# A change to a kernel

A Trainium2 kernel in raw Bass. Each change is traced through the code before it is run; then its result is given, and at the end why.

## The inputs

The reference program's inputs, by name, type and shape:

~~~text
L0_attn_x: float32 [8, 1024, 512]
L0_attn_Wq: float32 [512, 512]
L0_attn_bq: float32 [512]
L0_attn_Wk: float32 [512, 512]
L0_attn_bk: float32 [512]
L0_attn_Wv: float32 [512, 512]
L0_attn_bv: float32 [512]
L0_attn_Wo: float32 [512, 512]
L0_attn_bo: float32 [512]
L0_ffn_fast_b: float32 [16, 16]
L0_ffn_w_fc: float32 [2048, 512]
L0_ffn_w_proj: float32 [512, 2048]
L0_ffn_u: float32 [2048, 16]
L0_ffn_v: float32 [16, 512]
L0_ffn_gate: float32 []
~~~

## The kernel

This version passes the check below. Parts that the changes do not touch are left out, as marked.

~~~python
from contextlib import ExitStack
import concourse.bass as bass
from concourse import mybir
P = 128
BATCH, SEQ, D = 8, 1024, 512
HEADS, HD = 16, 32
HIDDEN, RANK = 2048, 16
WINDOW = 256
STEP = 256
TILES = STEP // P
PER_SEQ = SEQ // STEP
NSTEP = BATCH * PER_SEQ
KD = D // P
KH = HIDDEN // P
GROUP = P // HD
NGROUP = HEADS // GROUP
SLOTS = NGROUP * TILES * GROUP
NKC = WINDOW // P + 1
WIN = NKC * P
RING = 2 * STEP
ST = 3 * HD
HALF = GROUP * TILES // 2
KAPPA = 2.0 ** 15
QK_BITS = 11
LR = 6 * RANK
EXP_LN_SET = "natural_log_exp_and_others"
EPS = 1e-5
XS = 2.0 ** 11
NEG = -1e38
F32, F16, BF16, U32 = mybir.dt.float32, mybir.dt.float16, mybir.dt.bfloat16, mybir.dt.uint32
ALU, ACT, AX = mybir.AluOpType, mybir.ActivationFunctionType, mybir.AxisListType
NAT_SLOT, XT_SLOT = {22: 0}, {39: 0}
A_STATS, STAT_OUT, STAT_IN = {36: 0, 38: 1}, {41: 0}, {44: 0}
A_NORM, A_SPLIT = {46: 0, 48: 1}, {50: 0, 52: 1}
QK_SLOT = {25: (0, 0), 29: (0, 1), 31: (1, 0), 33: (1, 1), 39: (2, 0), 41: (2, 1), 47: (3, 0), 49: (3, 1)}
V_SLOT = {35: (0, 0), 37: (0, 1), 43: (1, 0), 45: (1, 1)}
STACK_SLOT = {21: 0, 29: 1, 37: 2, 44: 3}
XR_SLOT = {19: 0, 20: 1}
WO_SLOT = {18: (0, 0), 19: (0, 1), 21: (1, 0), 23: (1, 1)}
Y_NORM, B_STATS, B_NORM = {23: 0, 27: 1}, {26: 0, 30: 1}, {28: 0, 32: 1}
Z_SLOT = {40: 0}
FF1_SLOT = {44 + 2 * m: m for m in range(8)}
FF2_PIECES = 4
FF2_SLOT = {59: (0, 0), 60: (0, 1), 62: (0, 2), 64: (0, 3), 66: (1, 0), 68: (1, 1), 70: (1, 2), 74: (1, 3)}
PIECES = 8
QK_EARLY = ({25: (0, 0), 26: (0, 1), 27: (1, 0), 28: (1, 1), 29: (2, 0), 30: (2, 1), 64: (3, 0), 65: (3, 1)},
            {39: (0, 0), 40: (0, 1), 41: (1, 0), 42: (1, 1), 43: (2, 0), 44: (2, 1), 45: (3, 0), 46: (3, 1)})
V_EARLY = ({66: (0, 0), 67: (0, 1), 68: (1, 0), 69: (1, 1)}, {47: (0, 0), 48: (0, 1), 49: (1, 0), 50: (1, 1)})
FIRST_STACK = {35: 0, 37: 1, 39: 2, 75: 3}
SECOND_X, VALUE_SCALE, WO_SCALE = 24, 25, 62
PIECE_SLOT = {34: 0, 60: 1, 66: 2, 73: 3, 80: 4, 87: 5, 95: 6, 103: 7}
PIECE_LOAD = {75: 4, 82: 5, 89: 6, 96: 7}
CONST_SLOT = {86: 0, 89: 1, 91: 2, 92: 3, 93: 4, 94: 5, 113: 6, 115: 7}
BEGIN, DRAIN = -2, 3
LAG_EXP, LAG_PARTS, LAG_SHIFT, LAG_PLACE = 1, 2, 4, 5
LAG_T, LAG_TEXP, LAG_MASK, LAG_PV, LAG_OT_HI, LAG_OT_LO = 12, 13, 14, 16, 17, 18
def need(eng, sem, value):
    if isinstance(value, int) and value <= 0:
        return
    eng.wait_ge(sem, value)
def settled_wait(eng, consts, sem, value):
    if not isinstance(value, int):
        value = eng.to_reg(value)
    eng.wait_ge(consts, 1)
    eng.wait_ge(sem, value)
class Iteration:
    def __init__(self, t, p):
        self.t, self.p = t, p
    def has(self, k):
        return not isinstance(self.t, int) or 0 <= self.t + k < NSTEP
    def step(self, k):
        return self.t + k, (self.p + k) % PER_SEQ
def run_iterations(eng, body):
    for t in range(BEGIN, NSTEP + DRAIN):
        body(Iteration(t, t % PER_SEQ))
def due(it, table, slot, lag, base, early=None, late=0):
    for back in range(3):
        if it.has(base - back):
            t, p = it.step(base - back)
            at = slot - lag + back * SLOTS
            entry = early[t].get(at - late) if early and t < 2 else table.get(at)
            if entry is not None:
                yield t, p, entry
def prologue(it, table, slot, lag):
    entry = table.get((it.t - BEGIN) * SLOTS + slot - lag)
    if entry is not None:
        yield entry
def lagged(it, slot, lag):
    j = slot - lag
    back = 0 if j >= 0 else 1
    return (it.has(-back), *it.step(-back), j + back * SLOTS)
def block_of(j):
    return j // (TILES * GROUP), j // GROUP % TILES, j % GROUP
def tile_of(p, i):
    hg, half, r = i // (2 * GROUP), i // GROUP % 2, i % GROUP
    if p:
        return hg, half, r, i
    return (hg, half, r, hg * GROUP + r) if half else None
def tiles_before(t, p):
    return t * 28 - (0, 12, 8, 4)[p]
def tiles_through(t, p, hg):
    if isinstance(t, int) and t < 0:
        return 0
    return tiles_before(t, p) + tile_of(p, 2 * GROUP * hg + 2 * GROUP - 1)[3] + 1
def group_of(tile):
    seq, n = divmod(tile, 112)
    p, n = (0, 2 * n) if n < 16 else (1 + (n - 16) // 32, (n - 16) % 32)
    return (seq * PER_SEQ + p) * NGROUP + n // (2 * GROUP)
def key_chunks(p, qc):
    c = p * TILES + qc
    return [(i, c - NKC + 1 + i) for i in range(NKC) if c - NKC + 1 + i >= 0]
def steps(nc, A, W, out):
    with ExitStack() as ctx:
        def sb(name, shape, dt):
# ... lines 115 to 142 left out
        x1 = sb("x1", [P, 2, TILES, D], F32)
        x2T = sb("x2T", [P, 2, KD, STEP], F16)
        z_h, z_m, z6 = (sb(n, [LR, STEP], BF16) for n in ("z_h", "z_m", "z6"))
        z_r = sb("z_r", [LR, STEP], F32)
        r32, sq32 = sb("r32", [P, 2, 2 * STEP], F32), sb("sq32", [P, 2, 2 * STEP], F32)
        r2 = sb("r2", [P, 2, KH, STEP], F16)
        yc = yb
        lnst = sb("lnst", [P, 4, 6], F32)
        lnmv = sb("lnmv", [P, 4, 2], F32)
        lnve = sb("lnve", [P, 4, 1], F32)
        lnrs = sb("lnrs", [P, 4, 2], F32)
        rows_hop = nc.dram_tensor("rows_hop", (2, STEP, 2), F32, kind="Internal").ap()
        x2_hop = nc.dram_tensor("x2_hop", (2, TILES, P, D), F32, kind="Internal").ap()
        qk_hop = nc.dram_tensor("qk_hop", (NGROUP, P, 4 * STEP), F16, kind="Internal").ap()
        Sb = [bank("S0"), bank("S1")]
        Tb, Ob = bank("Tb"), bank("Ob")
        Fb = [bank("F0"), bank("F1")]
        Ab, Cb = bank("Ab"), bank("Cb")
        t1w = W["t1"][:].rearrange("p m k n -> p (m k n)").bitcast(F32)
        t2w = W["t2"][:].rearrange("p a b -> p (a b)").bitcast(F32)
        w_raw = [b[:, h * 4 * D:(h + 1) * 4 * D] for b in (t1w, t2w) for h in range(2)]
        r2w = r2[:].rearrange("p a m n -> p (a m n)")
        PTw = PT[:].rearrange("p t b n -> p (t b n)")
        r2_raw = [r2w.bitcast(F32)[:, h * 4 * D:(h + 1) * 4 * D] for h in range(2)]
        f_raw = [PTw[:, 0:4 * D], PTw[:, 4 * D:8 * D], r2_raw[0], r2_raw[1], r2_raw[0], r2_raw[1], r2_raw[0], r2_raw[1]]
        f_junk = V[:, 6:8].rearrange("p c d -> p (c d)").bitcast(F16)
        f_masks = [b[:].rearrange("p a n -> p (a n)").bitcast(F16).rearrange("p (h w n) -> p h w n", h=2, w=2)[:, h]
                   for b in (sq32, r32) for h in range(2)]
        u_stack = V[:, 4:6].rearrange("p c d -> p (c d)").bitcast(BF16).rearrange("p (m c) -> p m c", m=KH)
        def carve(tile, widths):
            flat, at, out = tile, 0, []
            for w in widths:
                out.append(flat[:, at:at + w])
                at += w
            return out
        u_in, u_sc, u_r, u_part, vp, vsq, idb, idn = carve(
            x1[:].rearrange("p a i d -> p (a i d)"),
            (KH * RANK, KH * RANK, KH * RANK, 3 * KH * RANK // 2, KD * LR, KD * RANK, P // 2, P // 2))
        idb, idn = idb.bitcast(BF16), idn.bitcast(F16)
        u_in, u_sc, u_r = (b.rearrange("p (m r) -> p m r", m=KH) for b in (u_in, u_sc, u_r))
        u_part = u_part.bitcast(BF16).rearrange("p (g m r) -> p g m r", g=3, m=KH)
        vp, vsq = vp.rearrange("p (k c) -> p k c", k=KD), vsq.rearrange("p (k c) -> p k c", k=KD)
        (v_in, idf, idh, fbT, fb6, bqk, gate, red, redA, bnd, p2, inv, vss, pow_in, pow_ex, pow_out, g23, usq, s1, s2p, s2,
         h1, h2, fac, s2c, sW) = carve(
            yb[:].rearrange("p i d -> p (i d)"), (D, P, P // 2, RANK, LR, 2 * KD, 1, 9, 9, 9, 9, 9, 2, 2, 2, 2, 2, KH, KH, 4 * KD,
                                                  KD, 2 * KH, 2 * KD, KH, KD, 4))
        v_in, fbT, fb6 = v_in[0:RANK], fbT[0:RANK], fb6[0:RANK]
        idh = idh.bitcast(F16)
        bqk = bqk.rearrange("p (w c) -> p w c", w=2)
        h1, h2 = h1.rearrange("p (s m) -> p s m", s=2), h2.rearrange("p (s m) -> p s m", s=2)
        x_raw = xa[:].rearrange("p i d -> p (i d)").rearrange("p (k n) -> p k n", k=KD)
        x_first = V[:, 4:8].rearrange("p (t i) d -> p t i d", t=2)
        x_bank = (Tb, Ob)
        def natural_of(t):
            return x_first[:, t] if t < 2 else xa
        def split_source(t, i):
            return x_bank[i][:, :].rearrange("p (k n) -> p k n", k=KD) if t < 2 else x_raw[:, :, i * P:(i + 1) * P]
        def turned_of(t):
            return OT if t == 1 else xT
        names = """w_in0 w_in1 w_in2 w_in3 small0 small1 pool_ready key_rows w_hi w_lo w_scale col_max turned_max
            max_read qk_consts attn_consts f_in0 f_in1 f_in2 f_in3 f_in4 f_in5 f_in6 f_in7 f_sums f_mask f_block f_back neg_ready
            dve_step fac_done pool_step fb6_done vp_full pow_in_done pow_done s2_ready s2_full s2_done u_ready u_block u_back
            xn_in0 xn_in1 xt_in a_nat x_block a_st a_mv a_ve a_rs stat_out stat_in a_sub a_xn a_xh a_xl
            A_full Q_free V_free qk_hi_done qk_lo_done qk_out0 qk_out1 qk_out2 qk_out3 stacked0 stacked1 stacked2 stacked3
            S_full S_done S_exp lse_done isum_done shift_cd shift_a shift_b parts_hi parts_done shift_turned shift_done
            T_full T_exp T_masked PV_done OT_hi OT_lo
            xr_in0 xr_in1 y_st y_mv y_ve y_rs y_n x1_done b_st b_mv b_ve b_rs b_xn b_turned x2_out0 x2_out1 x2_in0 x2_in1 b_xh b_xl
            C_full C_free z_hi z_r1 z_mid z_done F_full0 F_full1 F_free0 F_free1 r2_hi r2_sq r2_lo
            c_st c_mv c_ve c_rs c_n c_out stored0 stored1""".split()
        M = {n: sem(n) for n in names}
        column_bank = (Fb[0], Fb[0], Fb[0], Ob, Cb)
        def x2_blocks(part, i):
            return x2T[:, part, :, i * P:(i + 1) * P].rearrange("p k (a j) -> p k a j", a=GROUP)
        def landed(i):
            return r32[:, i].rearrange("p (a k j) -> p k a j", a=GROUP, k=KD)
        def w_part(w, a):
            return W["w"][:, w, :, a].rearrange("p c k n -> p c (k n)")
        NA = 6
        NC = 3
        NF = 5
        def qk_pos(t, hg):
            return hg if t < 2 else (0, 1, 3, 5)[hg]
        def v_pos(t, i):
            return 4 + i if t < 2 else (2, 4)[i]
        def a_bank(t, pos):
            return Cb if t < 2 and pos % 2 else Ab
        def a_freed(t, pos):
            t, pos = divmod(t * NA + pos, NA)
            for i in range(TILES):
                if pos == v_pos(t, i):
                    return M["V_free"], t * TILES + i + 1
            for hg in range(NGROUP):
                if pos == qk_pos(t, hg):
                    return M["Q_free"], t * NGROUP + hg + 1
        def a_wait(pe, t, pos):
            if t == 2 and pos == 0:
                pe.wait_ge(M["Q_free"], t * NGROUP)
                pe.wait_ge(M["V_free"], t * TILES)
            elif t or pos > 1:
                need(pe, *a_freed(t, pos - (2 if t < 2 else 1)))
        def xrow(ap, t, i):
            if isinstance(t, int):
                r0 = t * STEP + i * P
                return ap[r0:r0 + P, :]
            return ap[bass.ds(t * STEP + i * P, P), :]
        block = ctx.enter_context(nc.Block())
# ... lines 249 to 255 stand in the diff
            def load_turned(t):
                sp.wait_ge(M["a_mv"], (t + 1) * TILES)
                sp.dma_start(x_raw.rearrange("p k n -> p (k n)"), A["xt"][t]).then_inc(M["xt_in"], 16)
            def rows_out(t):
                sp.wait_ge(M["a_rs"], t + 1)
                need(sp, M["stat_in"], (t - 3) * 16)
                sp.dma_start(rows_hop[t % 2].rearrange("(i p) c -> p i c", p=P), amv[:, t % 2]).then_inc(M["stat_out"], 16)
            def rows_in(t):
                sp.wait_ge(M["stat_out"], (t - 1) * 16)
                need(sp, M["a_xn"], (t - 2) * TILES)
                src = rows_hop[t % 2].rearrange("(o s) c -> o (s c)", o=1).to_broadcast([P, 2 * STEP])
                sp.dma_start(xrows[:].rearrange("p s c -> p (s c)"), src).then_inc(M["stat_in"], 16)
            def x2_out(t, i):
                sp.wait_ge(M["b_turned"], t * TILES + i + 1)
                need(sp, M[f"x2_in{i}"], (t - 1) * 16)
                hop = x2_hop[t % 2, i].rearrange("(b i) (a n) -> a i b n", b=GROUP, a=GROUP)
                for a in range(GROUP):
                    sp.dma_start(hop[a], sq32[a * HD:(a + 1) * HD, i].rearrange("p (b n) -> p b n", b=GROUP)
                                 ).then_inc(M[f"x2_out{i}"], 16)
            def x2_in(t, i):
                sp.wait_ge(M[f"x2_out{i}"], (t + 1) * GROUP * 16)
                need(sp, M["r2_lo"], t * (KH // 2) - 1 + i if t else 0)
                sp.dma_start(r32[:, i], x2_hop[t % 2, i]).then_inc(M[f"x2_in{i}"], 16)
            def weights():
                def load_weight(w):
                    sp.dma_start(w_raw[w], A[("Wq", "Wk", "Wv", "Wo")[w]]).then_inc(M[f"w_in{w}"], 16)
                load_natural(0)
                load_weight(0)
                for k, name in enumerate(("bq", "bk")):
                    sp.dma_start(bqk[:, k, :], A[name]).then_inc(M["small0"], 16)
                load_weight(1)
                load_natural(1)
                load_weight(2)
                sp.dma_start(W["bv"][:], A["bv"].rearrange("(a d) -> a d", a=1).to_broadcast([P, D])).then_inc(M["small1"], 16)
                sp.dma_start(W["bo"][:], A["bo"].rearrange("(a d) -> a d", a=1).to_broadcast([P, D])).then_inc(M["small1"], 16)
                sp.dma_start(u_in, A["u"].rearrange("(m p) r -> p m r", p=P)).then_inc(M["small1"], 16)
                sp.dma_start(v_in, A["v"]).then_inc(M["small1"], 16)
# ... lines 293 to 298 stand in the diff
                    sp.wait_ge(M["key_rows"], 3)
                sp.wait_ge(M["shift_turned"], n + 1)
                need(sp, M["T_full"], tiles_through(t - 1, (p - 1) % PER_SEQ, hg))
                rows = turned[ST:ST + 2 * GROUP].rearrange("p (o a) n -> p o (a n)", o=1)
                sp.dma_start(QK3[ST:ST + 2 * GROUP, hg * GROUP:(hg + 1) * GROUP, 0, :],
                             rows.to_broadcast([2 * GROUP, GROUP, STEP])).then_inc(M["shift_done"], 16)
            def stage(t, hg):
                sp.wait_ge(M["qk_hi_done"], t * NGROUP + hg + 1)
                sp.wait_ge(M["qk_lo_done"], t * NGROUP + hg + 1)
                need(sp, M[f"stacked{hg}"], t * 6 * 16)
                sp.dma_start(qk_hop[hg], qkp[:, hg % 2].rearrange("p w a n -> p (w a n)")).then_inc(M[f"qk_out{hg}"], 16)
            def stack(t, p, hg):
                ring = 1 + p % (RING // STEP)
                sp.wait_ge(M[f"qk_out{hg}"], (t + 1) * 16)
                need(sp, M["T_full"], tiles_through(t - 1, (p - 1) % PER_SEQ, hg))
                pieces = qk_hop[hg].rearrange("(r i) (j n) -> i r j n", r=GROUP, n=STEP)
                for term, parts_of in enumerate(((0, 2), (0, 3), (1, 2))):
                    for block, j in zip((0, ring), parts_of):
                        sp.dma_start(QK3[term * HD:(term + 1) * HD, hg * GROUP:(hg + 1) * GROUP, block, :],
                                     pieces[:, :, j]).then_inc(M[f"stacked{hg}"], 16)
            def body(it):
                for s in range(SLOTS):
                    ok, t, p, j = lagged(it, s, LAG_SHIFT)
                    if ok and j % 8 == 7:
                        place_shift(t, p, j // 8)
                    for t, p, _ in due(it, STAT_IN, s, 0, 3):
                        if t > 1:
                            rows_in(t)
                    for t, p, _ in due(it, STAT_OUT, s, 0, 3):
                        if t > 1:
                            rows_out(t)
                    for t, p, i in due(it, B_NORM, s, 3, -1):
                        x2_in(t, i)
                    for t, p, i in due(it, B_NORM, s, 1, -1):
                        x2_out(t, i)
                    for t, p, _ in due(it, XT_SLOT, s, 0, 3):
# ... lines 335 to 341 stand in the diff
                    for t, p, (hg, w) in due(it, QK_SLOT, s, 4, 2, QK_EARLY, 3):
                        if w == 1:
                            stage(t, hg)
                    for t, p, hg in due(it, STACK_SLOT, s, 0, 1):
                        if t > 0:
                            stack(t, p, hg)
                    for t, p, (i, piece) in due(it, FF2_SLOT, s, 6, -1):
                        if piece == FF2_PIECES - 1:
                            sp.wait_ge(M["c_out"], t * TILES + i + 1)
                            sp.dma_start(xrow(out, t, i), yc[:, i, :]).then_inc(M[f"stored{i}"], 16)
                    for t, p, i in due(it, XR_SLOT, s, 0, -1):
                        if t == 0:
                            sp.wait_ge(M["u_block"], 2)
                        need(sp, M["c_out"], (t - 2) * TILES + i + 1)
                        sp.dma_start(x1[:, p % 2, i, :], xrow(A["x"], t, i)).then_inc(M[f"xr_in{i}"], 16)
            weights()
            run_iterations(sp, body)
            for i in range(TILES):
                sp.wait_ge(M[f"stored{i}"], 16 * NSTEP)
        @block.tensor
        def _(pe):
            def turn_columns(k, cols):
                pe.wait_ge(M["col_max"], k + 1)
                need(pe, M["max_read"], k)
                if k == 3:
                    pe.wait_ge(M["a_xl"], 2 * TILES)
                for j, c in enumerate(cols):
                    mm = pe.transpose(column_bank[k][:, j * P:(j + 1) * P], c.to_broadcast([P, P]), idf)
                mm.then_inc(M["turned_max"], 1)
            def turn_x(t, i):
                pe.wait_ge(M["a_nat"], t * TILES + i + 1)
                need(pe, M["a_xl"], t * TILES)
                for k in range(KD):
                    mm = pe.transpose(x_bank[i][:, k * P:(k + 1) * P], x_first[:, t, i, k * P:(k + 1) * P], idf)
                mm.then_inc(M["x_block"], 1)
            def weights():
                pe.wait_ge(M["pool_ready"], 2)
                turn_columns(0, [red[:, 0:1]])
                for i in range(TILES):
                    turn_x(0, i)
                turn_columns(1, [red[:, c:c + 1] for c in range(1, 4)])
            def turn_piece(n, q):
                g = 4 * n + q
                pe.wait_ge(M["f_mask"], g + 1)
                if g == 0:
                    pe.wait_ge(M["pool_ready"], 3)
                    pe.wait_ge(M["neg_ready"], 1)
                    pe.wait_ge(M["max_read"], 3)
                need(pe, M["f_back"], g - 1)
                for j in range(KD):
                    for w, sign in enumerate((idh, idn)):
                        mm = pe.matmul(Fb[g % 2][:, j * P:(j + 1) * P], f_masks[g % 4][:, w, j * P:(j + 1) * P], sign,
                                       start=(w == 0), stop=(w == 1), skip_group_check=True)
                mm.then_inc(M["f_block"], 1)
            def turn_factors(h):
                pe.wait_ge(M["u_ready"], 1)
                if h == 0:
                    pe.wait_ge(M["pool_ready"], 4)
                    pe.wait_ge(M["max_read"], 5)
# ... lines 401 to 476 left out
            def values(t, i, half):
                if half == 0:
# ... lines 479 to 481 left out
                    pe.wait_ge(M["a_xl"], t * TILES + i + 1)
# ... lines 483 to 488 left out
            def queries_keys(t, hg, w):
                if t == 0 and hg == 0:
                    pe.wait_ge(M["w_lo"], w + 1)
                if w == 0:
                    a_wait(pe, t, qk_pos(t, hg))
                    pe.wait_ge(M["a_xl"], (t + 1) * TILES)
# ... lines 495 to 562 left out
            def body(it):
                for s in range(SLOTS):
# ... lines 565 to 585 left out
                    for q in range(4):
                        for n in prologue(it, PIECE_SLOT, s, 7 + q):
# ... lines 588 to 611 left out
        def _(act):
# ... lines 613 to 685 left out
            def a_hi(t, i):
                if t < 2:
                    act.wait_ge(M["x_block"], t * TILES + i + 1)
                else:
                    act.wait_ge(M["a_xn"], (t - 2) * TILES + i + 1)
                    act.wait_ge(M["A_full"], t * NA if t > 2 else NA)
                cols = slice(i * P, (i + 1) * P)
                act.activation(turned_of(t)[:, 0, :, cols], split_source(t, i), ACT.Copy).then_inc(M["a_xh"], 1)
# ... lines 694 to 727 left out
            def body(it):
                for s in range(SLOTS):
# ... lines 730 to 749 left out
                    for n in prologue(it, PIECE_LOAD, s, 0):
                        load_piece(n)
                    for q in range(4):
                        for n in prologue(it, PIECE_SLOT, s, 8 + q):
# ... lines 754 to 760 left out
                    for q in range(4):
                        for n in prologue(it, PIECE_SLOT, s, q):
# ... lines 763 to 778 left out
        def _(v):
# ... lines 780 to 886 left out
                    v.wait_ge(M["vp_full"], 1)
                    then(v.tensor_copy(vp.rearrange("p k c -> p (k c)"), Cb[:, 0:KD * LR]))
                    then(v.tensor_tensor(vsq, vp[:, :, 0:RANK], vp[:, :, 0:RANK], ALU.mult))
                    v.tensor_reduce(vss[:, 0:1], vsq, AX.XY, ALU.add).then_inc(M["col_max"], 1)
                if k == 1:
                    read_columns(4, redA[:, 8:9], 0, 1, ALU.max)
                    read_columns(4, vss[:, 1:2], 1, 2, ALU.add).then_inc(M["max_read"], 1)
                    v.wait_ge(M["max_read"], 5)
                    v.tensor_tensor(pow_in[:, 0:1], redA[:, 7:8], vss[:, 1:2], ALU.mult)
                    v.scalar_tensor_tensor(g23[:, 0:1], gate, -1.0, gate, ALU.mult, ALU.max)
                    v.tensor_copy(pow_in[:, 1:2], vss[:, 1:2]).then_inc(M["pow_in_done"], 1)
                if k == 2:
                    v.wait_ge(M["pow_in_done"], 1)
                    v.wait_ge(M["pow_done"], 1)
                    v.tensor_scalar(bnd[:, 7:8], pow_out[:, 1:2], 1.01, None, ALU.mult)
                    then(v.scalar_tensor_tensor(g23[:, 1:2], g23[:, 0:1], 23.0, pow_out[:, 0:1], ALU.mult, ALU.mult))
                    then(v.scalar_tensor_tensor(bnd[:, 8:9], redA[:, 8:9], 1.01 * D, g23[:, 1:2], ALU.mult, ALU.add))
                    inverse_powers(7, 9)
                    v.tensor_scalar(c[:, 8:9], inv[:, 8:9], 2.0 ** 6 / XS, None, ALU.mult)
                    v.tensor_tensor(c[:, 9:10], p2[:, 8:9], p2[:, 8:9], ALU.mult)
                    v.tensor_scalar(c[:, 10:11], inv[:, 7:8], 2.0 ** 14, None, ALU.mult)
                    v.tensor_scalar(c[:, 11:12], p2[:, 7:8], 2.0 ** -14, gate, ALU.mult, ALU.mult)
                    then(v.reciprocal(fac, s1))
                if k == 3:
                    v.tensor_scalar(W["c1"][:], s1, c[:, 8:9], None, ALU.mult)
                    v.tensor_scalar(fac, fac, c[:, 11:12], None, ALU.mult)
                    then(v.tensor_scalar(vp, vp, c[:, 10:11], None, ALU.mult), "fac_done")
                    then(v.tensor_copy(W["v"][:, 0], vp))
                    v.tensor_tensor(W["v"][:, 1], vp, W["v"][:, 0], ALU.subtract)
                if k == 6:
                    v.tensor_scalar(s2c, s2, c[:, 9:10], 2.0 ** -12, ALU.mult, ALU.mult).then_inc(M["s2_ready"], 1)
                if k == 7:
                    v.wait_ge(M["s2_full"], 1)
                    v.tensor_copy(W["s2"][:], Fb[0][:, :]).then_inc(M["s2_done"], 1)
            def masked_scores(t, p, j):
                hg, qc, r = block_of(j)
                c0 = key_chunks(p, qc)[0][0] * P
                need(v, M["S_exp"], t * SLOTS + j - (1 if j < SLOTS % NSM else NSM - 1))
                if j % 8 == 0:
                    need(v, M["shift_a"], t * NGROUP + hg - 1)
                settled_wait(v, W["consts"], M["S_full"], t * SLOTS + j + 1)
                v.tensor_tensor_reduce(Sm[:, j % NSM, c0:WIN], Sb[j % 2][:, c0:WIN], W["mask"][:, c0:WIN],
                                       W["c"][:, 3:4], 3e38, ALU.add, ALU.min,
                                       nmax[:, hg % 2, j % 8:j % 8 + 1]).then_inc(M["S_done"], 1)
            def turn_shift(t, hg):
                n = t * NGROUP + hg
                v.wait_ge(M["parts_done"], n + 1)
                need(v, M["shift_done"], n * 16)
                for q in range(GROUP):
                    ins = v.transpose(turned[ST:P, :, q * HD:(q + 1) * HD], parts[q * HD:(q + 1) * HD])
                ins.then_inc(M["shift_turned"], 1)
            def out_lo(t, hg):
                v.wait_ge(M["OT_hi"], t * NGROUP + hg + 1)
                v.tensor_tensor(OT[:, 1, hg, :], Ob[:, 0:STEP], OT[:, 0, hg, :], ALU.subtract).then_inc(M["OT_lo"], 1)
            def ln_stats(k, row, x, n):
                v.bn_stats(lnst[:, row, :], x).then_inc(M[k + "_st"], 1)
                settled_wait(v, W["consts"], M[k + "_st"], n + 1)
                v.bn_aggr(lnmv[:, row, :], lnst[:, row, :]).then_inc(M[k + "_mv"], 1)
                v.wait_ge(M[k + "_mv"], n + 1)
            def a_stats(t, i):
                n = t * TILES + i
                if i == 0:
                    v.wait_ge(M[f"xn_in{t % 2}"], (t // 2 + 1) * 16)
                    need(v, M["stat_out"], (t - 3) * 16)
                v.bn_stats(lnst[:, 0, :], natural_of(t)[:, i, :]).then_inc(M["a_st"], 1)
                v.wait_ge(M["a_st"], n + 1)
                v.bn_aggr(amv[:, t % 2, i, :], lnst[:, 0, :]).then_inc(M["a_mv"], 1)
                v.wait_ge(M["a_mv"], n + 1)
                if i == TILES - 1:
                    v.tensor_scalar(ave[:, t % 2, :], amv[:, t % 2, :, 1], EPS, XS ** -2, ALU.add,
                                    ALU.mult).then_inc(M["a_ve"], 1)
            def a_rows(t, i):
                v.wait_ge(M["a_rs"], t + 1)
                x = x_first[:, t, i]
                v.tensor_scalar(x, x, amv[:, t, i, 0:1], amv[:, t, i, 1:2], ALU.subtract, ALU.mult).then_inc(M["a_nat"], 1)
            def a_lo(t, i):
                v.wait_ge(M["a_xh"], t * TILES + i + 1)
                cols = slice(i * P, (i + 1) * P)
                v.tensor_tensor(turned_of(t)[:, 1, :, cols], split_source(t, i), turned_of(t)[:, 0, :, cols],
                                ALU.subtract).then_inc(M["a_xl"], 1)
            def v_evacuate(t, p, i):
                v.wait_ge(M["A_full"], t * NA + v_pos(t, i) + 1)
                if t == 2 and i == 0:
                    v.wait_ge(M["u_block"], 2)
                need(v, M["PV_done"], (t - 2) * NGROUP)
                v.scalar_tensor_tensor(V[:, p * TILES + i, :], a_bank(t, v_pos(t, i))[:, :], W["c"][:, 2:3], W["bv"][:],
                                       ALU.mult, ALU.add).then_inc(M["V_free"], 1)
            def qk_hi(t, hg):
                v.wait_ge(M["Q_free"], t * NGROUP + hg + 1)
                if hg > 1:
                    v.wait_ge(M[f"qk_out{hg - 2}"], (t + 1) * 16)
                else:
                    need(v, M[f"qk_out{hg + 2}"], t * 16)
                v.tensor_copy(qkp[:, hg % 2, :, 0], qk32[:, hg % 2]).then_inc(M["qk_hi_done"], 1)
            def y_evacuate(t, i):
                v.wait_ge(M["C_full"], t * NC + i + 1)
                need(v, M[f"stored{i}"], (t - 1) * 16)
                v.scalar_tensor_tensor(yb[:, i], Cb[:, :], W["c"][:, 4:5], W["bo"][:], ALU.mult,
                                       ALU.add).then_inc(M["C_free"], 1)
            def y_stats(t, i):
                n = t * TILES + i
                v.wait_ge(M["C_free"], t * TILES + i + 1)
                ln_stats("y", 1, yb[:, i], n)
                v.tensor_scalar(lnve[:, 1, :], lnmv[:, 1, 1:2], EPS, None, ALU.add).then_inc(M["y_ve"], 1)
            def y_norm(t, i):
                n = t * TILES + i
                v.wait_ge(M["y_rs"], n + 1)
                v.tensor_scalar(yb[:, i], yb[:, i], lnmv[:, 1, 0:1], lnrs[:, 1, 0:1], ALU.subtract,
                                ALU.mult).then_inc(M["y_n"], 1)
            def b_stats(t, p, i):
                n = t * TILES + i
                v.wait_ge(M["x1_done"], n + 1)
                ln_stats("b", 2, x1[:, p % 2, i, :], n)
                v.tensor_scalar(lnve[:, 2, :], lnmv[:, 2, 1:2], EPS, XS ** -2, ALU.add,
                                ALU.mult).then_inc(M["b_ve"], 1)
            def b_norm(t, p, i):
                n = t * TILES + i
                v.wait_ge(M["b_rs"], n + 1)
                v.tensor_scalar(yb[:, i], x1[:, p % 2, i, :], lnmv[:, 2, 0:1], lnrs[:, 2, 0:1], ALU.subtract,
                                ALU.mult).then_inc(M["b_xn"], 1)
            def b_turn(t, i):
                n = t * TILES + i
                v.wait_ge(M["b_xn"], n + 1)
                need(v, M["r2_lo"], t * (KH // 2) - 1 + i if t else 0)
                v.transpose(sq32[:, i].rearrange("p (b k j) -> p k b j", b=GROUP, k=KD),
# ... lines 1012 to 1044 left out
            def body(it):
                for s in range(SLOTS):
# ... lines 1047 to 1111 left out
                    for w in prologue(it, {VALUE_SCALE: 2}, s, 8):
                        value_consts()
                    for w in prologue(it, {WO_SCALE: 3}, s, 0):
                        output_max()
                    for w in prologue(it, {WO_SCALE: 3}, s, 6):
                        output_scale()
                    for w in prologue(it, {WO_SCALE: 3}, s, 10):
                        weight_lo(w)
                    for n in prologue(it, PIECE_SLOT, s, 4):
                        thresholds(n)
                    for q in range(4):
                        for n in prologue(it, PIECE_SLOT, s, 5 + q):
                            ternary(n, q)
                    for k in prologue(it, CONST_SLOT, s, 0):
                        ffn_consts(k)
            weights()
            run_iterations(v, body)
        @block.gpsimd
        def _(g):
            def rstd(k, row, n):
                g.wait_ge(M[k + "_ve"], n + 1)
                g.tensor_tensor(lnrs[:, row, 0:1], lnve[:, row, :], W["nhalf"][:], ALU.pow).then_inc(M[k + "_rs"], 1)
            zero = g.to_reg(0.0)
            def a_rstd(t):
                g.wait_ge(M["a_ve"], t + 1)
                g.tensor_tensor(amv[:, t % 2, :, 1], ave[:, t % 2, :], W["nhalf"][:].to_broadcast([P, TILES]),
                                ALU.pow).then_inc(M["a_rs"], 1)
            def a_norm(t, i):
                n = (t - 2) * TILES + i
                g.wait_ge(M["stat_in"], (t - 1) * 16)
                g.wait_ge(M["xt_in"], (t - 1) * 16)
                x = x_raw[:, :, i * P:(i + 1) * P]
                mean, rs = (xrows[:, i * P:(i + 1) * P, c].rearrange("p (k n) -> p k n", k=1).to_broadcast([P, KD, P])
                            for c in range(2))
                g.tensor_tensor(x, x, mean, ALU.subtract).then_inc(M["a_sub"], 1)
                g.wait_ge(M["a_sub"], n + 1)
                g.tensor_tensor(x, x, rs, ALU.mult).then_inc(M["a_xn"], 1)
            def weights():
                g.memset(W["nhalf"][:], -0.5).then_inc(W["consts"], 1)
                g.memset(idf, 0.0)
                g.memset(W["mask"][:], 0.0)
                g.memset(W["zsel"][:], -1.0)
                g.memset(W["ksel"][:], 0.0)
                g.memset(parts[:], 0.0)
                g.memset(pow_ex, 0.5).then_inc(M["pool_ready"], 1)
                g.wait_ge(M["pool_ready"], 1)
                g.affine_select(out=idf, in_=idf, compare_op=ALU.not_equal, fill=1.0, base=0,
                                pattern=[[-1, P]], channel_multiplier=1).then_inc(M["pool_ready"], 1)
                g.wait_ge(M["pool_ready"], 2)
                g.tensor_copy(idh, idf).then_inc(M["pool_ready"], 1)
                g.tensor_copy(idb, idf).then_inc(M["pool_ready"], 1)
                a_rstd(0)
                m0, m2 = W["mask"][:, 0:P], W["mask"][:, WIN - P:WIN]
                g.affine_select(out=m0, in_=m0, compare_op=ALU.is_gt, fill=NEG, base=0,
                                pattern=[[1, P]], channel_multiplier=-1)
                g.affine_select(out=m2, in_=m2, compare_op=ALU.is_ge, fill=NEG, base=0,
                                pattern=[[-1, P]], channel_multiplier=1)
                for col, group in ((0, 3), (1, 5)):
                    zs = W["zsel"][:, col:col + 1]
                    last = g.affine_select(out=zs, in_=zs, compare_op=ALU.is_ge, fill=0.0, base=-group * RANK,
                                           pattern=[[0, 1]], channel_multiplier=1)
                last.then_inc(M["pool_ready"], 1)
                a_rstd(1)
                for part in range(2):
                    last = g.affine_select(out=W["ksel"][:], in_=W["ksel"][:], compare_op=ALU.not_equal, fill=KAPPA,
                                           base=-ST - part * GROUP, pattern=[[-1, GROUP]], channel_multiplier=1)
                    last.then_inc(M["key_rows"], 1)
                    g.wait_ge(M["key_rows"], part + 1)
                g.memset(QK3[ST:P, :, 0, :], 0.0)
                for h in range(HEADS):
                    r = h % GROUP
                    last = g.tensor_copy(QK3[ST:P, h, 1:, :].rearrange("p b n -> p (b n)"),
                                         W["ksel"][ST:P, r:r + 1].to_broadcast([P - ST, RING]))
                last.then_inc(M["key_rows"], 1)
                g.wait_ge(M["key_rows"], 3)
                g.wait_ge(M["qk_consts"], 1)
            def low_rank_factors(k):
                def step(ins, n):
                    ins.then_inc(M["pool_step"], 1)
                    g.wait_ge(M["pool_step"], n)
                if k == 4:
                    g.wait_ge(M["fac_done"], 1)
                    step(g.tensor_tensor(u_sc, u_in, fac.rearrange("p (m o) -> p m o", o=1).to_broadcast([P, KH, RANK]),
                                         ALU.mult), 1)
                    step(g.tensor_copy(u_part[:, 0], u_sc), 2)
                    step(g.tensor_tensor(u_r, u_sc, u_part[:, 0], ALU.subtract), 3)
                if k == 5:
                    g.memset(u_stack[:, :, LR:P], 0.0)
                    step(g.tensor_copy(u_part[:, 1], u_r), 4)
                    step(g.tensor_tensor(u_part[:, 2], u_r, u_part[:, 1], ALU.subtract), 5)
                    for n, part in enumerate((0, 1, 2, 0, 1, 0)):
                        last = g.tensor_copy(u_stack[:, :, n * RANK:(n + 1) * RANK], u_part[:, part])
                    last.then_inc(M["u_ready"], 1)
            def shift_parts(t, hg):
                n = t * NGROUP + hg
                grp = nmax[:, hg % 2, :].rearrange("p (a r) -> p a r", a=TILES)
                lses, sms, ism = (b[:, hg % 2, :].rearrange("p (a r) -> p a r", a=TILES) for b in (lse, sums, isum))
                g.wait_ge(M["isum_done"], n + 1)
                g.tensor_tensor(shift_c[:], sms, ism, ALU.mult)
                g.tensor_tensor(shift_d[:], grp, lses, ALU.subtract).then_inc(M["shift_cd"], 1)
                g.wait_ge(M["shift_cd"], n + 1)
                g.tensor_tensor(shift[:], shift_d[:], shift_c[:], ALU.subtract).then_inc(M["shift_a"], 1)
                g.wait_ge(M["shift_a"], n + 1)
                scale = W["c"][:, 13:14].rearrange("p (a r) -> p a r", r=1).to_broadcast([P, TILES, GROUP])
                g.tensor_tensor(shift_u[:], shift[:], scale, ALU.mult).then_inc(M["shift_b"], 1)
                g.wait_ge(M["shift_b"], n + 1)
                need(g, M["shift_turned"], n)
                g.tensor_tensor(parts[:, :, 0:GROUP], shift[:], scale, ALU.mult).then_inc(M["parts_hi"], 1)
                g.wait_ge(M["parts_hi"], n + 1)
                g.tensor_tensor(parts[:, :, GROUP:2 * GROUP], shift_u[:], parts[:, :, 0:GROUP],
                                ALU.subtract).then_inc(M["parts_done"], 1)
            def mask_tile(t, p, i):
                hg, half, r, n = tile_of(p, i)
                settled_wait(g, W["consts"], M["T_exp"], tiles_before(t, p) + n + 1)
                blk = PT[:, (tiles_before(t, p) + n) % NPT, 0:3:2, :]
                if half == 0:
                    g.affine_select(out=blk, in_=blk, compare_op=ALU.is_gt, fill=zero, base=0,
                                    pattern=[[0, 2], [-1, P]], channel_multiplier=1).then_inc(M["T_masked"], 1)
                else:
                    g.affine_select(out=blk, in_=blk, compare_op=ALU.is_ge, fill=zero, base=0,
                                    pattern=[[0, 2], [1, P]], channel_multiplier=-1).then_inc(M["T_masked"], 1)
            def qk_lo(t, hg):
                g.wait_ge(M["qk_hi_done"], t * NGROUP + hg + 1)
                g.tensor_tensor(qkp[:, hg % 2, :, 1], qk32[:, hg % 2], qkp[:, hg % 2, :, 0],
                                ALU.subtract).then_inc(M["qk_lo_done"], 1)
            def first_residual(t, p, i):
                n = t * TILES + i
                g.wait_ge(M["y_n"], n + 1)
                g.wait_ge(M[f"xr_in{i}"], (t + 1) * 16)
                g.tensor_tensor(x1[:, p % 2, i, :], yb[:, i], x1[:, p % 2, i, :], ALU.add).then_inc(M["x1_done"], 1)
            def square(t, m):
                g.wait_ge(M[f"F_free{m % 2}"], t * NF + m // 2 + 1)
                need(g, M["r2_lo"], t * (KH // 2) + m - 1)
                g.tensor_tensor(sq32[:, m % 2], r32[:, m % 2], r32[:, m % 2], ALU.mult).then_inc(M["r2_sq"], 1)
            def second_residual(t, p, i):
                n = t * TILES + i
                g.wait_ge(M["c_n"], n + 1)
                g.tensor_tensor(yc[:, i, :], yc[:, i, :], x1[:, p % 2, i, :], ALU.add).then_inc(M["c_out"], 1)
            def body(it):
                for s in range(SLOTS):
# ... lines 1252 to 1257 left out
                    for t, p, i in due(it, A_STATS, s, 2, 3):
                        if t > 1 and i == TILES - 1:
                            a_rstd(t)
# ... lines 1261 to 1338 left out
~~~

## The check

Each version is built for the chip and then run in the instruction-level simulator with its race detector on. The run must end, and the outputs must be finite and agree with the reference within bounds. A version can fail by a data race, a semaphore race, a deadlock, NaN or inf, wrong values, a read of memory that it has not written, or a refusal by the build. The simulator fills memory that was never written with NaN and refuses most reads of bytes that still belong to an earlier tile. The race detector takes semaphore waits and drains, with what follows from them, as order. Queue order serves between TensorE's matmuls and transposes, except in the row-tile case below; on another engine it does not order a compute instruction's write after an earlier compute instruction's read, whatever the distance. It also counts as data races, when nothing orders them, two engines on one PSUM bank and 32-partition quadrant, reads included; two matmuls from different row tiles of one tiling mode into one bank and quadrant; and two Pool instructions in which different Q7 cores both read or both write the same 16 partitions, the cores being counted from each operand's start partition. A wait on an engine's compute instruction covers its earlier compute instructions. Most reads of SBUF or PSUM bytes last written under another tensor's name are refused, padding included.

## Change 1, to the kernel above

~~~diff
--- before.py
+++ after.py
@@ -249,7 +249,7 @@
         @block.sync
         def _(sp):
             def load_natural(t):
-                if t > 1:
+                if t > 2:
                     sp.wait_ge(M["a_xl"], t * TILES)
                 rows = A["x"][t * STEP:(t + 1) * STEP, :].rearrange("(i p) d -> p i d", p=P)
                 sp.dma_start(natural_of(t)[:], rows).then_inc(M[f"xn_in{t % 2}"], 16)
@@ -293,6 +293,7 @@
                 sp.dma_start(fbT, A["fast_b"]).then_inc(M["small1"], 16)
                 sp.dma_start(gate, A["gate"].rearrange("(a b) -> a b", a=1).to_broadcast([P, 1])).then_inc(M["small1"], 16)
                 load_weight(3)
+                load_natural(2)
             def place_shift(t, p, hg):
                 n = t * NGROUP + hg
                 if n == 0:
@@ -335,7 +336,7 @@
                         if t > 1:
                             load_turned(t)
                     for t, p, _ in due(it, NAT_SLOT, s, 0, 3):
-                        if t > 1:
+                        if t > 2:
                             load_natural(t)
                     for hg in prologue(it, FIRST_STACK, s, 0):
                         stack(0, 0, hg)
~~~

### Trace

1. The diff, in order.
- Hunk 1: in `load_natural`, the wait on `a_xl` now applies for `t > 2` only. It touches `xa`, `xn_in0`/`xn_in1` and `a_xl`.
- Hunk 2: `load_natural(2)` is appended to `weights()` on the sync queue, after `load_weight(3)`. It writes `xa` and adds 16 to `xn_in0`.
- Hunk 3: the call in `body` moves from `t > 1` to `t > 2`, so step 2 is not loaded twice.

2. Is any load lost or doubled? `run_iterations` passes Python integers, so `t` is concrete. Steps 0, 1 and 2 are now loaded in `weights()`, and steps 3 to 31 in `body`. `xn_in0` gets 16 for each even step and `xn_in1` 16 for each odd step. `a_stats` waits for `(t // 2 + 1) * 16`: 16 at t=0, 16 on `xn_in1` at t=1, 32 at t=2, 32 on `xn_in1` at t=3. The totals still match, so no wait starves.

3. Does the early load overwrite live bytes? `natural_of(t)` returns `x_first[:, t] if t < 2 else xa`. Steps 0 and 1 therefore live in `V[:, 4:8]`, and `split_source` takes their transposes from `Tb` and `Ob`. The printed scratch views are cut from `x1`, `yb`, `V`, `PT`, `r2`, `r32`, `sq32` and the `t1`/`t2` weights, none from `xa`. Lines 115 to 142 and some engine bodies are left out, so an unseen use of `xa` cannot be excluded, but no printed line makes one.

4. What follows that load in `xa`? `load_turned(2)` overwrites it after `sp.wait_ge(M["a_mv"], (t + 1) * TILES)`, which is 6. That count includes both `bn_aggr` of step 2, and each of those follows its `bn_stats` through `a_st`. `load_natural(3)` waits for `a_xl` at 6, after both `a_lo` of step 2 have read `x_raw`. The data in `xa` is ordered on both sides by printed lines.

5. What did the removed wait hold besides the buffer? Formerly `load_natural(2)` waited for `a_xl` at 4. Reaching 4 needs `a_lo` for both tiles of steps 0 and 1. Those need `x_block`, then `turn_x`, then `a_nat`, then `a_rows`, which waits on `a_rs`. `a_rs` follows `a_ve`, written at the end of `a_stats`. So the `xn_in0` wait for 16 in `a_stats(0)` had been passed before the next 16 could be added.

6. Does anything in the new place still give that order? The sync queue now issues, in sequence: `load_natural(0)`, `load_weight(0)`, the two small `bq`/`bk` copies, `load_weight(1)`, `load_natural(1)`, `load_weight(2)`, `bv`, `bo`, `u`, `v`, `fast_b`, `gate`, `load_weight(3)`, `load_natural(2)`. The whole of `weights()` is printed between the main listing and hunk 2. It holds no `wait_ge`; `load_weight` is a bare `dma_start`; `load_natural` at 0, 1 and now 2 skips its wait.

7. Could the sync queue order the completions itself? The Trainium skill's DMA page states that completion is not FIFO per issuing engine. Under why a DMA increments its semaphore by 16, it warns that two DMAs in flight on one semaphore can fill a wait between them: each of up to 16 engines posts its own +1, so a threshold can be reached while the first transfer is incomplete. That fits here exactly. With load 0 at 10 of its 16 increments and load 2 at 6, `v.wait_ge(M["xn_in0"], 16)` passes with part of `x_first[:, 0]` not landed.

8. Does the distance between the two loads close this? Several transfers lie between them, four of them weight loads, so on a typical timing load 0 lands long before load 2. That is timing, not order: no semaphore links load 0's completion, or the vector engine's wait, to the issue of load 2. The split into `xn_in0` and `xn_in1` keeps loads 0 and 1 apart, since those two are also issued without waits; parity does not separate 0 from 2.

9. Are the other thresholds affected? `xn_in1` at 16 for step 1 is met by load 1 alone, because load 3 waits for `a_xl` at 6. `xn_in0` at 32 for step 2 needs both even loads in full; load 4 waits for `a_xl` at 8, after `a_stats(2)`. Only the wait for 16 on `xn_in0` is ambiguous.

10. Weighing: the counts balance, nothing hangs, and the printed uses of `xa` are ordered. The fault is that the increments of `load_natural(0)` and `load_natural(2)` on `xn_in0` are unordered against the wait for 16 in `a_stats(0)`. It holds on every schedule as a missing order, even where the values would come out right. The unsafe read of `x_first[:, 0]` is its consequence, so the forecast is a report of a semaphore race on `xn_in0`.

Verdict before the run: it fails with a semaphore race (chance of passing: 6 in 100).

### Result

The version failed with a semaphore race.

~~~text
SemaphoreRace: SP (I-66) increments semaphore 143:xn_in0 from 16 to 32 and is not ordered after DVE (I-34634)'s wait for it >= 16, which can be met by SP (I-52) (incremented it to 16) and also by this update: on hardware the wait may pass after either.
~~~

## Trying a fix

Step 10 found this: I-52 is `load_natural(0)`, I-66 is `load_natural(2)`, and I-34634 is `a_stats(0)` waiting for 16 on `xn_in0`. The raise from 16 to 32 must follow the first 16, so the sync queue waits for them before issuing load 2.

~~~diff
--- before.py
+++ after.py
@@ -294,4 +294,5 @@
                 sp.dma_start(gate, A["gate"].rearrange("(a b) -> a b", a=1).to_broadcast([P, 1])).then_inc(M["small1"], 16)
                 load_weight(3)
+                sp.wait_ge(M["xn_in0"], 16)
                 load_natural(2)
             def place_shift(t, p, hg):
~~~

Before load 2 is issued, only load 0 can raise `xn_in0`, so 16 means all of load 0, and load 2's increments follow it. The new wait needs no compute engine and cannot close a cycle. The remaining risk is ordering that the old `a_xl` wait supplied elsewhere, such as for `amv[:, 0]`. There `a_lo` of step 1 still follows `a_rows` through `a_nat`, `x_block` and `a_xh`. Left-out uses of `xa` keep some doubt. Chance of passing: 89 in 100.

The patched version passed the check.

The pass confirms that ordering load 2 behind load 0's 16 increments ends the report, and it showed no second fault; the patched version was not run on a chip. The patch cures the fault and keeps the early load. It gives up the overlap of loads 0 and 2, and holds the sync queue's later entries until load 0 has landed. Waiting for `a_st` >= 1 there would also order load 2 after the wait in `a_stats(0)`, but hold the queue longer.

## Why change 1 failed

With two DMA loads on one semaphore, as here, the increment that a wait did not count is safe only if it is ordered after the wait or after the increments that the wait counted; the message says that load 2's update is not ordered after the wait and could itself meet it. Before the change, `sp.wait_ge(M["a_xl"], t * TILES)` supplied it, since `a_xl` >= 4 put load 2 behind `a_stats(0)`. The Trainium skill's DMA page supports harm on a chip: mixed increments can fill the count while load 0 is incomplete.

The trace in hindsight. The forecast was right. Steps 5 to 7 decided it and hold: the removed `a_xl` wait had kept load 2 behind the wait for 16, and nothing in `weights()` replaced it. The result bears out step 8: the transfers in between count as no order. Step 7's split of 10 and 6 is an illustration, not run. The `a_mv` count of 6 for `load_turned(2)` and the `a_xl` counts of 6 for load 3 and 8 for load 4 agree with the code. Step 3 rested partly on left-out lines for `xa` and said so; its list passes over `x_raw`, a printed view of `xa`, which step 4 takes up. The pass of the patched version found no fault in those uses.

To carry over. When a DMA load is moved earlier and its wait dropped, check what that wait ordered besides the buffer: another load on the same completion semaphore may now be in flight with it, so that a lower threshold can be met by either.
